# A change to a kernel

A Trainium2 kernel in raw Bass. Each change is traced through the code before it is run; then its result is given, and at the end why.

## The inputs

From the reference program:

~~~python
kernel_name = 'mk_conv_preact_d1_conv_nhwc768_8fdda3'
_drawn_inputs = setup_inputs
def setup_inputs(seed: int = 0):
    np.random.seed(seed)
    _w = jnp.asarray
    def _rec_inputs():
        import jax
        import jax.numpy as jnp
        _gk = jax.random.key(seed)
        x = 7.572e-06 + 1 * jax.random.normal(jax.random.fold_in(_gk, 1), (64, 14, 14, 768), jnp.float32)
        return x
    x = _rec_inputs()
    def _L0_conv_setup():
        import jax, jax.numpy as jnp
        import numpy as np
        B, H, W = (64, 14, 14)
        DIM, NH, LORA = (768, 12, 4)
        HD = DIM // NH
        key = jax.random.key(seed)
        ks = jax.random.split(key, 12)
        s = 0.02
        return {'x': jax.random.normal(ks[0], (B, H, W, DIM), dtype=jnp.float32), 'qkv_w': jax.random.normal(ks[1], (3 * DIM, DIM), dtype=jnp.float32) * s, 'qkv_b': jax.random.normal(ks[2], (3 * DIM,), dtype=jnp.float32) * s, 'proj_w': jax.random.normal(ks[3], (DIM, DIM), dtype=jnp.float32) * s, 'proj_b': jax.random.normal(ks[4], (DIM,), dtype=jnp.float32) * s, 'la_q': jax.random.normal(ks[5], (LORA, DIM), dtype=jnp.float32) * s, 'lb_q': jax.random.normal(ks[6], (DIM, LORA), dtype=jnp.float32) * s, 'la_v': jax.random.normal(ks[7], (LORA, DIM), dtype=jnp.float32) * s, 'lb_v': jax.random.normal(ks[8], (DIM, LORA), dtype=jnp.float32) * s, 'rel_pos_h': jax.random.normal(ks[9], (2 * H - 1, HD), dtype=jnp.float32) * s, 'rel_pos_w': jax.random.normal(ks[10], (2 * W - 1, HD), dtype=jnp.float32) * s}
    _L0_conv_all = _L0_conv_setup()
    _L0_conv_in = {k: v for k, v in _L0_conv_all.items() if k in ('qkv_w', 'qkv_b', 'proj_w', 'proj_b', 'la_q', 'lb_q', 'la_v', 'lb_v', 'rel_pos_h', 'rel_pos_w', )}
    del _L0_conv_all
    return {
        "x": x,
        "L0_conv_qkv_w": _L0_conv_in["qkv_w"],
        "L0_conv_qkv_b": _L0_conv_in["qkv_b"],
        "L0_conv_proj_w": _L0_conv_in["proj_w"],
        "L0_conv_proj_b": _L0_conv_in["proj_b"],
        "L0_conv_la_q": _L0_conv_in["la_q"],
        "L0_conv_lb_q": _L0_conv_in["lb_q"],
        "L0_conv_la_v": _L0_conv_in["la_v"],
        "L0_conv_lb_v": _L0_conv_in["lb_v"],
        "L0_conv_rel_pos_h": _L0_conv_in["rel_pos_h"],
        "L0_conv_rel_pos_w": _L0_conv_in["rel_pos_w"],
    }
def setup_inputs(seed=0):
    import zlib
    import numpy as np
    out = dict(_drawn_inputs(seed))
    spreads = {}
    factors = {'L0_conv_qkv_b': 5.121,
     'L0_conv_proj_b': 2.778,
     'L0_conv_la_q': 8.0,
     'L0_conv_lb_q': 8.0,
     'L0_conv_la_v': 8.0,
     'L0_conv_lb_v': 8.0,
     'L0_conv_rel_pos_h': 8.0,
     'L0_conv_rel_pos_w': 8.0}
    for name, (base, spread) in spreads.items():
        noise = np.random.default_rng([zlib.crc32(name.encode()), seed]).standard_normal(out[name].shape)
        drawn = base * np.exp(spread * noise) if base else spread * noise
        out[name] = jnp.asarray(drawn.astype(out[name].dtype))
    for name, factor in factors.items():
        out[name] = (out[name] * factor).astype(out[name].dtype)
    return out
~~~

## The kernel

This version passes the check below. Parts that the changes do not touch are left out, as marked.

~~~python
from contextlib import ExitStack
import concourse.bass as bass
from concourse import mybir
F32 = mybir.dt.float32
F16 = mybir.dt.float16
U32 = mybir.dt.uint32
ALU = mybir.AluOpType
ACT = mybir.ActivationFunctionType
AX = mybir.AxisListType
RMAX = bass.bass_isa.ReduceOp.max
B, H, W, C = 64, 14, 14, 768
NH, HD = 12, 64
LORA = 4
GROUPS = 32
EPS = 1e-5
PAIRS = B // 2
TOK = H * W
HALF = TOK // 2
NT = 2 * TOK
CT = C // 128
HP = NH // 2
GP = C // GROUPS // CT
SW = H * 2 * HP
RC = 3
RCH = (H + RC - 1) // RC
REL_ONE = 4096.0
REL_EXP = float(8.0 / REL_ONE)
SCALE = HD ** -0.5
PHASE1 = [("Q", 0, 0), ("S", 1, 5, 1), ("T", 1, 5, 0), ("N", 1, 5, 1), ("P", 1, 4, 1),
          ("Q", 0, 1), ("Q", 0, 2), ("P", 1, 5, 0), ("T", 1, 5, 1), ("Q", 0, 3), ("P", 1, 5, 1), ("Q", 0, 4),
          ("Q", 0, 5), ("Y", 1, 0), ("R", 0, 0), ("Y", 1, 1), ("Z", 1, 0), ("R", 0, 1),
          ("Y", 1, 2), ("Z", 1, 1), ("R", 0, 2), ("Y", 1, 3), ("Z", 1, 2), ("R", 0, 3), ("R", 0, 4),
          ("K", 0, 0), ("Z", 1, 3), ("Y", 1, 4), ("Y", 1, 5), ("Z", 1, 4),
          ("S", 0, 0, 0), ("N", 0, 0, 0), ("V", 0, 0), ("Z", 1, 5), ("VX", 0, 0)]
NEXT = {
    "pe": [("", "X0 X1", "", "X2"), ("", "X3 X4", "", "X5"), ("", "G0", "", "G1"), ("", "", "", ""), ("", "", "", "")],
    "act": [("", "X0 X1", "", "X2"), ("", "X3 X4", "", "X5"), ("", "", "", "G1"), ("", "H0", "", ""),
            ("H1", "H2", "", "")],
    "dve": [("", "", "X0 X1", "X2"), ("", "", "X3 X4", "X5 M0"), ("", "G0", "", "G1"), ("H0", "", "H1", ""),
# ... lines 40 to 43 left out
    for hp in range(1, HP):
# ... lines 45 to 54 left out
MIDDLE = PHASE1 + phase2("pe")
ACT_ORDER = PHASE1 + phase2("act")
DVE_ORDER = [PHASE1[1], PHASE1[0]] + PHASE1[2:] + phase2("dve")
RING_KINDS = ("Q", "K", "V", "VX", "R", "Y", "Z", "X", "G")
RING_STEPS = [s for s in MIDDLE if s[0] in RING_KINDS]
PER_PAIR = {"Q": 6, "K": 6, "V": 6, "VX": 6, "R": RCH, "Y": 6, "Z": 6, "X": 6, "G": 2}
def ring_bank(step):
    n = RING_STEPS.index(step)
    return (n + (n >= RING_STEPS.index(("Q", 0, 2))) + (n >= RING_STEPS.index(("Q", 0, 4)))) % 3
def ring_before(order, before, n):
    bank = ring_bank(order[n])
    for s in reversed(order[:n]):
        if s[0] in RING_KINDS and ring_bank(s) == bank:
            return s, 0
    for s in reversed(before):
        if s[0] in RING_KINDS and ring_bank(s) == bank:
            return s, 1
    return None, 0
class Turn:
    def __init__(self, q, par, half):
        self.q, self.par, self.half = q, par, half
    def of(self, old):
        if old == 0:
            return self
        if self.par == 0:
            return Turn(self.q - old, 1, self.half - (1 if old == 1 else 0))
        return Turn(self.q - old, 0, self.half + (1 if old == -1 else 0))
def wait(eng, sem, per, q, k):
    if isinstance(q, int):
        if per * q + k > 0:
            eng.wait_ge(sem, per * q + k)
    else:
        eng.wait_ge(sem, q * per + k)
def walk(eng, steps, middle, loop_pairs):
    first = [s for s in middle if s[1] != 1]
    last = [s for s in middle if s[1] != -1]
    lead = [s for s in middle if s[1] == -1]
    tail = [s for s in middle if s[1] == 1]
    steps("lead", lead, [], Turn(-1, 1, -1))
    steps("first", first, lead, Turn(0, 0, 0))
    with eng.Fori(0, loop_pairs // 2) as it:
        steps("loop", middle, middle, Turn(it * 2 + 1, 1, it))
        steps("loop", middle, middle, Turn(it * 2 + 2, 0, it + 1))
    n = loop_pairs + 1
    steps("last", last, middle, Turn(n, n % 2, n // 2))
    steps("tail", tail, last, Turn(n + 1, (n + 1) % 2, (n + 1) // 2))
def build(nc, x, qkv_w, qkv_b, proj_w, proj_b, la_q, lb_q, la_v, lb_v, rel_h, rel_w, out, pairs=PAIRS):
    V, A, T, G = nc.vector, nc.scalar, nc.tensor, nc.gpsimd
    with ExitStack() as keep:
        def sb(stack, name, shape, dt):
            return stack.enter_context(nc.sbuf_tensor(name, shape, dt))
# ... lines 106 to 110 left out
        ident = sb(keep, "ident", [128, 128], F32)
# ... lines 112 to 121 left out
        x_in = [keep.enter_context(nc.semaphore(f"x_in{i}")) for i in range(2)]
# ... lines 123 to 126 left out
def prepare(nc, g):
    V, A, T, G, sb = g["V"], g["A"], g["T"], g["G"], g["sb"]
    w_hi, w_lo, rt_hi, rt_lo, onehot = g["w_hi"], g["w_lo"], g["rt_hi"], g["rt_lo"], g["onehot"]
    ident, gmean, bias, pw, inv = g["ident"], g["gmean"], g["bias"], g["pw"], g["inv"]
    NR = 2 * H - 1
    with ExitStack() as own:
# ... lines 133 to 145 left out
        ring = own.enter_context(nc.psum_tensor("prep_ring", [128, 4, 512], F32))
        lora_ps = own.enter_context(nc.psum_tensor("lora_ps", [128, 4, 512], F32))
        sem = lambda name: own.enter_context(nc.semaphore(name))
# ... lines 149 to 154 left out
        turned, hi_made, lo_made = sem("turned"), sem("hi_made"), sem("lo_made")
# ... lines 156 to 159 left out
        @block.sync
        def _(sp):
            sp.dma_start(la[:, 0, :], g["la_q"]).then_inc(lora_in, 16)
            sp.dma_start(la[:, 1, :], g["la_v"]).then_inc(lora_in, 16)
            sp.dma_start(lbT[:, 0, :], g["lb_q"].rearrange("c r -> r c"),
                         allow_slow_non_contiguous=True).then_inc(lora_in, 16)
            sp.dma_start(lbT[:, 1, :], g["lb_v"].rearrange("c r -> r c"),
                         allow_slow_non_contiguous=True).then_inc(lora_in, 16)
            for i, src in ((0, g["qkv_w"][0:C]), (1, g["qkv_w"][C:2 * C]), (3, g["proj_w"]),
                           (2, g["qkv_w"][2 * C:3 * C])):
                sp.dma_start(stage[:, CT * i:CT * i + CT, :],
                             src.rearrange("(j p) c -> p j c", p=128)).then_inc(w_in[i], 16)
            sp.dma_start(g["x_sb"][:, 0], g["x_rows"][0]).then_inc(g["x_in"][0], 16)
        @block.scalar
        def _(act):
            act.dma_start(bias[:, 0:18], g["qkv_b"].rearrange("(j p) -> p j", p=128),
                          allow_slow_non_contiguous=True).then_inc(small_in, 16)
            act.dma_start(bias[:, 18:24], g["proj_b"].rearrange("(j p) -> p j", p=128),
                          allow_slow_non_contiguous=True).then_inc(small_in, 16)
            for copy in range(2):
                act.dma_start(rel[:, 0, copy, :], g["rel_h"]).then_inc(small_in, 16)
                act.dma_start(rel[:, 1, copy, :], g["rel_w"]).then_inc(small_in, 16)
            act.wait_ge(scaled, 1)
            for n, (grp, t, j0) in enumerate(turns):
                act.wait_ge(turned, n + 1)
                A.activation(w_hi[:, t, 128 * j0:128 * j0 + 384], ring[:, n % 4, 0:384], ACT.Copy,
                             scale=inv[:, grp:grp + 1]).then_inc(hi_made, 1)
            act.wait_ge(rel_ps_done, 1)
            for ax in range(2):
                A.activation(rel16[:, 0, ax, :], lora_ps[:, ax, 0:TOK], ACT.Copy,
                             scale=inv[:, 4:5]).then_inc(rel_hi_made, 1)
        @block.gpsimd
        def _(pool):
            count = [0]
            def step(ins):
                count[0] += 1
                ins.then_inc(pool_step, 1)
                pool.wait_ge(pool_step, count[0])
            step(G.memset(ident[:, :], 0.0))
            step(G.affine_select(out=ident[:, :], in_=ident[:, :], compare_op=ALU.not_equal, fill=1.0, base=0,
                                 pattern=[[-1, 128]], channel_multiplier=1))
            step(G.memset(gmean[:, :], 1.0 / GP))
            view = gmean[:, :].rearrange("p (a b) -> p a b", b=GP)
            step(G.affine_select(out=view, in_=view, compare_op=ALU.is_ge, fill=0.0, base=0,
                                 pattern=[[-GP, 128 // GP], [0, GP]], channel_multiplier=1))
            step(G.affine_select(out=view, in_=view, compare_op=ALU.is_ge, fill=0.0, base=GP - 1,
                                 pattern=[[GP, 128 // GP], [0, GP]], channel_multiplier=-1))
            step(G.memset(pick[:, :, :], 0.0))
            step(G.affine_select(out=pick[:, :, :], in_=pick[:, :, :], compare_op=ALU.not_equal, fill=1.0,
                                 base=1 - H, pattern=[[-1, H], [1, H]], channel_multiplier=1))
            step(G.memset(onehot[:, :], 0.0))
            for quad in range(4):
                view = onehot[:, :].rearrange("p (h w) -> p h w", h=H)
                pattern = [[-1, H], [0, W]] if quad % 2 == 0 else [[0, H], [-1, W]]
                for part in range(2):
                    step(G.affine_select(out=view, in_=view, compare_op=ALU.not_equal, fill=REL_ONE,
                                         base=-(32 * quad + 16 * part), pattern=pattern, channel_multiplier=1))
            step(G.memset(mask[:, :], 0.0))
            for at in range(16, 128, 16):
                step(G.affine_select(out=mask[:, :], in_=mask[:, :], compare_op=ALU.is_ge,
                                     fill=float(at // 16 % 2), base=at - 1, pattern=[[0, 1]],
                                     channel_multiplier=-1))
            G.memset(mx[:, :], 0.0).then_inc(consts_made, 1)
            pool.wait_ge(maxima, 1)
            G.partition_all_reduce(top[:, :], mx[:, :], 128, RMAX).then_inc(reduced, 1)
        @block.vector
        def _(dve):
            count = [0]
            def step(ins):
                count[0] += 1
                ins.then_inc(dve_step, 1)
                dve.wait_ge(dve_step, count[0])
# ... lines 232 to 235 left out
            def maximum(i):
                V.tensor_reduce(mx[:, i:i + 1], stage[:, CT * i:CT * i + CT, :], AX.XY, ALU.max,
                                apply_absolute_value=True)
# ... lines 239 to 259 left out
            step(V.tensor_tensor(mx[:, 0:3], mx[:, 0:3], bmx[:, 0:3], ALU.max))
            V.tensor_scalar(mx[:, :], mx[:, :], 1e-30, None, ALU.max).then_inc(maxima, 1)
            dve.wait_ge(reduced, 1)
            step(V.tensor_tensor(pw[:, :].bitcast(U32), top[:, :].bitcast(U32), expo[:, :], ALU.bitwise_and))
# ... lines 264 to 275 left out
            for n, (grp, t, j0) in enumerate(turns):
                dve.wait_ge(hi_made, n + 1)
                V.scalar_tensor_tensor(w_lo[:, t, 128 * j0:128 * j0 + 384], ring[:, n % 4, 0:384],
                                       inv[:, grp:grp + 1], w_hi[:, t, 128 * j0:128 * j0 + 384],
                                       ALU.mult, ALU.subtract).then_inc(lo_made, 1)
            for ax in range(2):
                dve.wait_ge(rel_hi_made, ax + 1)
                V.scalar_tensor_tensor(rel16[:, 1, ax, :], lora_ps[:, ax, 0:TOK], inv[:, 4:5],
                                       rel16[:, 0, ax, :], ALU.mult, ALU.subtract).then_inc(rel_lo_made, 1)
            dve.wait_ge(rel_lo_made, 2)
            for part, table in enumerate((rt_hi, rt_lo)):
# ... lines 287 to 291 left out
        @block.tensor
        def _(pe):
            pe.wait_ge(lora_in, 16 * 4)
            for n, j in enumerate(lora_tiles):
                if n >= 2:
                    pe.wait_ge(merged, n - 1)
                which, jj = n // CT, n % CT
                for half in range(2):
                    last = T.matmul(lora_ps[:, 2 * (n % 2) + half, 0:384],
                                    lbT[:, which, 128 * jj:128 * jj + 128],
                                    la[:, which, 384 * half:384 * half + 384], start=True, stop=True)
                last.then_inc(lora_done, 1)
            pe.wait_ge(merged, 12)
            pe.wait_ge(small_in, 16 * 6)
            pe.wait_ge(pool_step, 7)
            for ax in range(2):
                last = T.matmul(lora_ps[:, ax, 0:TOK], rel[:, ax, :, :].rearrange("r c d -> r (c d)"),
                                pick[:, :, :].rearrange("r a b -> r (a b)"), start=True, stop=True)
            last.then_inc(rel_ps_done, 1)
            pe.wait_ge(w_in[1], 16)
            pe.wait_ge(w_in[3], 16)
            for n, (grp, t, j0) in enumerate(turns):
                if n >= 4:
                    pe.wait_ge(lo_made, n - 3)
                for i in range(3):
                    if grp < 3:
                        src = stage[:, j0 + i, :].rearrange("p (a b) -> p b a", b=CT)[:, t, :]
                    else:
                        src = stage[:, j0 + i, 128 * t:128 * t + 128]
                    last = T.transpose(ring[:, n % 4, 128 * i:128 * i + 128], src, ident[:, :])
                last.then_inc(turned, 1)
def attend(nc, g, pairs):
    V, A, T, G, sb = g["V"], g["A"], g["T"], g["G"], g["sb"]
    w_hi, w_lo, rt_hi, rt_lo = g["w_hi"], g["w_lo"], g["rt_hi"], g["rt_lo"]
    onehot = g["onehot"]
    ident, gmean, bias = g["ident"], g["gmean"], g["bias"]
# ... lines 328 to 331 left out
    with ExitStack() as own:
        S = lambda name, shape, dt: sb(own, name, shape, dt)
        sem = lambda name: own.enter_context(nc.semaphore(name))
# ... lines 335 to 337 left out
        q_hi = S("q_hi", [128, HP, NT], F16)
        q_lo = S("q_lo", [128, HP, NT], F16)
        qw_hi = S("qw_hi", [128, HP, W, 2 * H], F16)
        qw_lo = S("qw_lo", [128, HP, W, 2 * H], F16)
        k_hi = S("k_hi", [128, 2, NT], F16)
        k_lo = S("k_lo", [128, 2, NT], F16)
        rel_sb = S("rel_sb", [128, HP, NT], F16)
        rel_q = S("rel_q", [128, HP, NT], F16)
        rel_part = S("rel_part", [128, 2, RC * SW], F16)
        vT = S("vT", [128, 2, NT], F32)
        v_hi = S("v_hi", [HALF, 2, 4, 128], F16)
        v_lo = S("v_lo", [HALF, 2, 4, 128], F16)
        prob = S("prob", [HALF, 2, 2, 2, TOK], F32)
        pT_hi = S("pT_hi", [HALF, 2, 2, 2 * TOK], F16)
        pT_lo = S("pT_lo", [HALF, 2, 2, 2 * TOK], F16)
        o_hi = S("o_hi", [128, HP, NT], F16)
        o_lo = S("o_lo", [128, HP, NT], F16)
        yT = S("yT", [128, 2, NT], F32)
        y_sb = S("y_sb", [HALF, 2, 4, 128], F32)
        row_max = S("row_max", [HALF, 2, 4], F32)
        neg_max = S("neg_max", [HALF, 2, 4], F32)
        row_sum = S("row_sum", [HALF, 2, 4], F32)
        row_inv = S("row_inv", [HALF, 2, 4], F32)
        stats = S("stats", [128, 2, CT, 6], F32)
        mean_var = S("mean_var", [128, 2, 2], F32)
        mean = S("mean", [128, 2], F32)
        spread = S("spread", [128, 2], F32)
        var_eps = S("var_eps", [128, 2], F32)
        rstd = S("rstd", [128, 2], F32)
        minus_half = S("minus_half", [128, 2], F32)
        ring = own.enter_context(nc.psum_tensor("ring", [128, 3, 512], F32))
        score = own.enter_context(nc.psum_tensor("score", [128, 2, 512], F32))
        pT = own.enter_context(nc.psum_tensor("pT", [128, 2, 512], F32))
        o_ps = own.enter_context(nc.psum_tensor("o_ps", [128, 512], F32))
        y_out = [sem("y_out0"), sem("y_out1")]
        rel_copied = sem("rel_copied")
        y_sb_free = sem("y_sb_free")
        done = {k: sem(f"done_{k}") for k in RING_KINDS}
        read = {k: sem(f"read_{k}") for k in RING_KINDS}
        hi_made = {k: sem(f"hi_made_{k}") for k in ("Q", "K", "VX", "R")}
        scores_done, neg_max_made, exps_done, probs_ready = (
            sem("scores_done"), sem("neg_max_made"), sem("exps_done"), sem("probs_ready"))
        pT_done, pT_hi_made, pT_lo_made = sem("pT_done"), sem("pT_hi_made"), sem("pT_lo_made")
        pv_done, o_hi_made, o_lo_made = sem("pv_done"), sem("o_hi_made"), sem("o_lo_made")
        row_max_made, row_inv_made = sem("row_max_made"), sem("row_inv_made")
        minus_half_made = sem("minus_half_made")
        stats_made, dev_made, rstd_made = sem("stats_made"), sem("dev_made"), sem("rstd_made")
        group_in, normed, xn_hi_made, xn_lo_made = sem("group_in"), sem("normed"), sem("xn_hi_made"), sem("xn_lo_made")
        block = own.enter_context(nc.Block())
        @block.sync
        def _(sp):
            def load(turn):
                q = turn.q
                if not (isinstance(q, int) and q < 2):
                    wait(sp, read["Z"], 6, q - 2, 6)
                sp.dma_start(x_sb[:, turn.par], x_rows[q]).then_inc(x_in[turn.par], 16)
            def store(turn, m):
                wait(sp, read["Z"], 6, turn.q, m + 1)
                sp.dma_start(out_rows[turn.q][:, :, 128 * m:128 * m + 128],
                             y_sb[:, m % 2]).then_inc(y_out[m % 2], 16)
            def copy_rel(turn):
                wait(sp, read["R"], RCH, turn.q, RCH)
                for head in range(2):
                    for ax in range(2):
                        at = 64 * head + 32 * ax
                        sp.dma_start(rel_q[at:at + 32],
                                     rel_sb[64 * ax + 32 * head:64 * ax + 32 * head + 32]).then_inc(rel_copied, 16)
            def steps(phase, order, before, turn):
                if phase not in ("lead", "first"):
                    for m in range(3):
                        store(turn.of(1), m)
                if phase not in ("lead", "tail"):
                    copy_rel(turn)
                if phase not in ("lead", "first"):
                    for m in range(3, 6):
                        store(turn.of(1), m)
                if phase not in ("lead", "last", "tail"):
                    load(turn.of(-1))
                if phase not in ("lead", "tail"):
                    if phase != "first":
                        for slot in range(2):
                            wait(sp, y_out[slot], 48, turn.q, 0)
                    sp.sem_inc(y_sb_free, 1)
            walk(sp, steps, MIDDLE, pairs - 2)
            for slot in range(2):
                sp.wait_ge(y_out[slot], 16 * 3 * pairs)
        @block.tensor
        def _(pe):
            def steps(phase, order, before, turn):
                for n, step in enumerate(order):
                    kind, old, k = step[:3]
                    t = turn.of(old)
                    if kind in RING_KINDS:
                        bank = ring_bank(step)
                        s, ago = ring_before(order, before, n)
                        if s is not None:
                            wait(pe, read[s[0]], PER_PAIR[s[0]], turn.q - ago - s[1], s[2] + 1)
                    if kind in ("Q", "K", "V"):
                        j = CT * "QKV".index(kind) + k
                        for c in range(CT):
                            if kind == "Q" and k == 0 and c % 2 == 0:
                                wait(pe, xn_lo_made, 3, t.q, c // 2 + 1)
                            for part, (w, xx) in enumerate(((w_hi, xn_hi), (w_hi, xn_lo), (w_lo, xn_hi))):
                                last = T.matmul(ring[:, bank, 0:NT], w[:, c, 128 * j:128 * j + 128],
# ... lines 442 to 444 left out
                    elif kind == "VX":
                        wait(pe, read["V"], 6, t.q, k + 1)
                        for i in range(4):
                            last = T.transpose(ring[0:HALF, bank, 128 * i:128 * i + 128],
                                               vT[:, k % 2, HALF * i:HALF * i + HALF], ident[:, :])
                        last.then_inc(done[kind], 1)
                    elif kind == "R":
                        if k == 0:
                            wait(pe, read["Q"], 6, t.q, 6)
                        T.matmul(ring[:, bank, 0:2], w_hi[:, 0, 0:128], w_hi[:, 0, 0:2], start=True, stop=True)
                        for i, row in enumerate(range(RC * k, min(RC * k + RC, H))):
# ... lines 456 to 467 left out
                    elif kind == "S":
                        unit = 2 * k + step[3]
                        if unit == 0:
                            wait(pe, rel_copied, 64, t.q, 64)
                        wait(pe, read["K"], 6, t.q, k + 1)
                        wait(pe, exps_done, 12, t.q, unit)
                        c0 = TOK * step[3]
                        keys = slice(c0, c0 + TOK)
                        for half in range(2):
                            qs = slice(c0 + HALF * half, c0 + HALF * half + HALF)
                            to = slice(TOK * half, TOK * half + TOK)
                            for part, (qq, kk) in enumerate(((q_hi, k_hi[:, k % 2, keys]), (q_lo, k_hi[:, k % 2, keys]),
                                                             (q_hi, k_lo[:, k % 2, keys]), (rel_q, onehot))):
                                for head in range(2):
                                    rows = slice(64 * head, 64 * head + 64)
                                    last = T.matmul(score[0:HALF, head, to], qq[rows, k, qs], kk[rows, :],
                                                    start=(part == 0), stop=(part == 3))
                        last.then_inc(scores_done, 1)
                    elif kind == "T":
                        unit = 2 * k + step[3]
                        wait(pe, probs_ready, 12, t.q, unit + 1)
                        wait(pe, pT_lo_made, 12, t.q, unit)
                        for head in range(2):
                            for kh in range(2):
                                for half in range(2):
                                    at = TOK * kh + HALF * half
                                    last = T.transpose(pT[0:HALF, head, at:at + HALF],
                                                       prob[:, step[3], head, half, HALF * kh:HALF * kh + HALF],
                                                       ident[0:HALF, 0:HALF])
                        last.then_inc(pT_done, 1)
                    elif kind == "P":
                        unit = 2 * k + step[3]
                        wait(pe, pT_lo_made, 12, t.q, unit + 1)
                        wait(pe, read["VX"], 6, t.q, k + 1)
                        if step[3] == 0:
                            wait(pe, o_lo_made, 6, t.q, k)
                        c0 = TOK * step[3]
                        for kh in range(2):
                            for part, (vv, pp) in enumerate(((v_hi, pT_hi), (v_hi, pT_lo), (v_lo, pT_hi))):
                                for head in range(2):
                                    rows = slice(64 * head, 64 * head + 64)
                                    last = T.matmul(o_ps[rows, c0:c0 + TOK], vv[:, k % 2, 2 * step[3] + kh, rows],
                                                    pp[:, step[3], head, TOK * kh:TOK * kh + TOK],
                                                    start=(kh == 0 and part == 0), stop=(kh == 1 and part == 2))
                        last.then_inc(pv_done, 1)
                    elif kind == "Y":
                        if k == 0:
                            wait(pe, o_lo_made, 6, t.q, 6)
                        j = 3 * CT + k
                        for c in range(HP):
                            for part, (w, oo) in enumerate(((w_hi, o_hi), (w_hi, o_lo), (w_lo, o_hi))):
                                last = T.matmul(ring[:, bank, 0:NT], w[:, c, 128 * j:128 * j + 128], oo[:, c, :],
                                                start=(c == 0 and part == 0), stop=(c == HP - 1 and part == 2))
                        last.then_inc(done[kind], 1)
                    elif kind == "Z":
                        wait(pe, read["Y"], 6, t.q, k + 1)
                        for i in range(4):
                            last = T.transpose(ring[0:HALF, bank, 128 * i:128 * i + 128],
                                               yT[:, k % 2, HALF * i:HALF * i + HALF], ident[:, :])
                        last.then_inc(done[kind], 1)
                    elif kind == "X":
                        if k == 0:
                            wait(pe, x_in[t.par], 16, t.half, 16)
                        for i in range(4):
                            src = x_sb[:, t.par, i, :].rearrange("p (a b) -> p b a", b=CT)[:, k, :]
                            last = T.transpose(ring[:, bank, HALF * i:HALF * i + HALF], src, ident[0:HALF, 0:HALF])
                        last.then_inc(done[kind], 1)
                    elif kind == "G":
                        wait(pe, group_in, 2, t.q, k + 1)
                        src = mean_var[:, :, 0] if k == 0 else spread[:, :]
                        T.matmul(ring[:, bank, 0:2], gmean[:, :], src, start=True, stop=True).then_inc(done[kind], 1)
            walk(pe, steps, MIDDLE, pairs - 2)
        @block.scalar
        def _(act):
            def steps(phase, order, before, turn):
                for step in order:
# ... lines 544 to 546 left out
                    if kind in ("Q", "K"):
                        wait(act, done[kind], 6, t.q, k + 1)
                        j = CT * "QK".index(kind) + k
                        to = q_hi[:, k, :] if kind == "Q" else k_hi[:, k % 2, :]
# ... lines 551 to 555 left out
                    elif kind == "V":
                        wait(act, done[kind], 6, t.q, k + 1)
                        A.activation(vT[:, k % 2, :], ring[:, bank, 0:NT], ACT.Copy).then_inc(read["V"], 1)
                    elif kind == "VX":
                        wait(act, done[kind], 6, t.q, k + 1)
                        if not (phase == "first" and k < 2):
                            wait(act, pv_done, 12, t.q, 2 * k - 2)
                        A.activation(v_hi[:, k % 2].rearrange("p a b -> p (a b)"), ring[0:HALF, bank, :],
                                     ACT.Copy).then_inc(hi_made[kind], 1)
                    elif kind == "R":
                        wait(act, done[kind], RCH, t.q, k + 1)
                        wait(act, read["R"], RCH, t.q, max(k - 1, 0))
                        n = SW * min(RC, H - RC * k)
                        A.activation(rel_part[:, k % 2, 0:n], ring[:, bank, 0:n], ACT.Copy,
                                     scale=rel_hi_scale[:, :]).then_inc(hi_made[kind], 1)
                    elif kind == "N":
                        unit = 2 * k + step[3]
                        wait(act, neg_max_made, 12, t.q, unit + 1)
                        for i in range(4):
                            head, half = i // 2, i % 2
                            last = A.activation(prob[:, step[3], head, half, :],
                                                score[0:HALF, head, TOK * half:TOK * half + TOK], ACT.Exp,
                                                bias=neg_max[:, step[3], i:i + 1], scale=exp_scale[0:HALF, :],
                                                accum_out=row_sum[:, step[3], i:i + 1])
                        last.then_inc(exps_done, 1)
                    elif kind == "T":
                        unit = 2 * k + step[3]
                        wait(act, pT_done, 12, t.q, unit + 1)
                        if not (phase == "first" and unit < 2):
                            wait(act, pv_done, 12, t.q, unit - 1)
                        A.activation(pT_hi[:, step[3]], pT[0:HALF, :, 0:2 * TOK], ACT.Copy).then_inc(pT_hi_made, 1)
                    elif kind == "P" and step[3] == 1:
                        wait(act, pv_done, 12, t.q, 2 * k + 2)
                        A.activation(o_hi[:, k, :], o_ps[:, 0:NT], ACT.Identity,
                                     bias=bias[:, 2 * CT + k:2 * CT + k + 1]).then_inc(o_hi_made, 1)
                    elif kind == "Y":
                        wait(act, done[kind], 6, t.q, k + 1)
                        if k >= 2:
                            wait(act, done["Z"], 6, t.q, k - 1)
                        A.activation(yT[:, k % 2, :], ring[:, bank, 0:NT], ACT.Identity,
                                     bias=bias[:, 3 * CT + k:3 * CT + k + 1],
                                     scale=y_scale[:, :]).then_inc(read["Y"], 1)
                    elif kind == "X":
                        wait(act, done[kind], 6, t.q, k + 1)
                        if k == 0:
                            wait(act, xn_lo_made, 3, t.q, 0)
                        A.activation(xT[:, k, :], ring[:, bank, 0:NT], ACT.Copy).then_inc(read["X"], 1)
                    elif kind == "H":
                        wait(act, normed, 3, t.q, k + 1)
                        two = slice(2 * k, 2 * k + 2)
                        A.activation(xn_hi[:, t.par, two], xT[:, two, :], ACT.Copy).then_inc(xn_hi_made, 1)
            walk(act, steps, ACT_ORDER, pairs - 2)
        @block.gpsimd
        def _(pool):
            def steps(phase, order, before, turn):
                for step in order:
                    if step[0] == "G" and step[2] == 1:
                        t = turn.of(step[1])
                        wait(pool, read["G"], 2, t.q, 2)
                        G.tensor_tensor(rstd[:, :], var_eps[:, :], minus_half[:, :], ALU.pow).then_inc(rstd_made, 1)
                    elif step[0] == "H":
                        t = turn.of(step[1])
                        wait(pool, xn_hi_made, 3, t.q, step[2] + 1)
                        two = slice(2 * step[2], 2 * step[2] + 2)
                        G.tensor_tensor(xn_lo[:, t.par, two], xT[:, two, :], xn_hi[:, t.par, two],
                                        ALU.subtract).then_inc(xn_lo_made, 1)
            G.memset(minus_half[:, :], -0.5).then_inc(minus_half_made, 1)
            pool.wait_ge(minus_half_made, 1)
            walk(pool, steps, ACT_ORDER, pairs - 2)
        @block.vector
        def _(dve):
            def steps(phase, order, before, turn):
                for n, step in enumerate(order):
                    kind, old, k = step[:3]
                    t = turn.of(old)
                    bank = ring_bank(step) if kind in RING_KINDS else 0
# ... lines 632 to 642 left out
                    elif kind == "VX":
                        wait(dve, hi_made[kind], 6, t.q, k + 1)
                        V.tensor_tensor(v_lo[:, k % 2].rearrange("p a b -> p (a b)"), ring[0:HALF, bank, :],
                                        v_hi[:, k % 2].rearrange("p a b -> p (a b)"),
                                        ALU.subtract).then_inc(read[kind], 1)
                    elif kind == "R":
                        wait(dve, hi_made[kind], RCH, t.q, k + 1)
# ... lines 650 to 663 left out
                    elif kind == "S":
                        unit = 2 * k + step[3]
                        wait(dve, scores_done, 12, t.q, unit + 1)
                        V.tensor_reduce(row_max[:, step[3], :],
                                        score[0:HALF, :, 0:2 * TOK].rearrange("p a (b k) -> p a b k", b=2),
                                        AX.X, ALU.max).then_inc(row_max_made, 1)
                        wait(dve, row_max_made, 12, t.q, unit + 1)
                        V.tensor_scalar(neg_max[:, step[3], :], row_max[:, step[3], :], neg_scale[0:HALF, :], None,
                                        ALU.mult).then_inc(neg_max_made, 1)
                    elif kind == "N":
                        unit = 2 * k + step[3]
                        wait(dve, exps_done, 12, t.q, unit + 1)
                        V.reciprocal(row_inv[:, step[3], :], row_sum[:, step[3], :]).then_inc(row_inv_made, 1)
                        wait(dve, row_inv_made, 12, t.q, unit + 1)
                        for i in range(4):
                            pr = prob[:, step[3], i // 2, i % 2, :]
                            last = V.tensor_scalar(pr, pr, row_inv[:, step[3], i:i + 1], None, ALU.mult)
                        last.then_inc(probs_ready, 1)
                    elif kind == "T":
                        unit = 2 * k + step[3]
                        wait(dve, pT_hi_made, 12, t.q, unit + 1)
                        V.tensor_tensor(pT_lo[:, step[3]], pT[0:HALF, :, 0:2 * TOK], pT_hi[:, step[3]],
                                        ALU.subtract).then_inc(pT_lo_made, 1)
                    elif kind == "P" and step[3] == 1:
                        wait(dve, o_hi_made, 6, t.q, k + 1)
                        V.scalar_tensor_tensor(o_lo[:, k, :], o_ps[:, 0:NT], bias[:, 2 * CT + k:2 * CT + k + 1],
                                               o_hi[:, k, :], ALU.add, ALU.subtract).then_inc(o_lo_made, 1)
                    elif kind == "Z":
                        wait(dve, done[kind], 6, t.q, k + 1)
                        if k >= 2:
                            wait(dve, y_out[k % 2], 48, t.q, 16 * (k // 2))
                        else:
# ... lines 696 to 698 left out
                    elif kind == "X":
                        wait(dve, read["X"], 6, t.q, k + 1)
                        for image in range(2):
                            V.bn_stats(stats[:, image, k, :],
                                       xT[:, k, TOK * image:TOK * image + TOK]).then_inc(stats_made, 1)
                    elif kind == "M":
                        wait(dve, stats_made, 12, t.q, 12)
# ... lines 706 to 708 left out
                    elif kind == "G" and k == 0:
                        wait(dve, done["G"], 2, t.q, 1)
                        V.tensor_copy(mean[:, :], ring[:, bank, 0:2]).then_inc(read["G"], 1)
                        wait(dve, read["G"], 2, t.q, 1)
                        V.tensor_tensor(spread[:, :], mean_var[:, :, 0], mean[:, :], ALU.subtract).then_inc(dev_made, 1)
                        wait(dve, dev_made, 2, t.q, 1)
                        V.tensor_tensor(spread[:, :], spread[:, :], spread[:, :], ALU.mult).then_inc(dev_made, 1)
                        wait(dve, dev_made, 2, t.q, 2)
                        V.tensor_tensor(spread[:, :], spread[:, :], mean_var[:, :, 1], ALU.add).then_inc(group_in, 1)
                    elif kind == "G":
                        wait(dve, done["G"], 2, t.q, 2)
                        V.tensor_scalar(var_eps[:, :], ring[:, bank, 0:2], EPS, None, ALU.add).then_inc(read["G"], 1)
                    elif kind == "H":
                        if k == 0:
                            wait(dve, rstd_made, 1, t.q, 1)
                        for image in range(2):
                            part = xT[:, 2 * k:2 * k + 2, TOK * image:TOK * image + TOK]
                            last = V.tensor_scalar(part, part, mean[:, image:image + 1], rstd[:, image:image + 1],
                                                   ALU.subtract, ALU.mult)
                        last.then_inc(normed, 1)
            walk(dve, steps, DVE_ORDER, pairs - 2)
_INS = ["x", "L0_conv_qkv_w", "L0_conv_qkv_b", "L0_conv_proj_w", "L0_conv_proj_b", "L0_conv_la_q",
        "L0_conv_lb_q", "L0_conv_la_v", "L0_conv_lb_v", "L0_conv_rel_pos_h", "L0_conv_rel_pos_w"]
def kernel(**inputs):
    import numpy as np
    import concourse.bacc as bacc
    from concourse.bass_utils import run_bass_kernel_spmd
    nc = bacc.Bacc("TRN2", target_bir_lowering=False, num_devices=1)
    arrays, args = {}, []
    for name in _INS:
        a = np.ascontiguousarray(inputs[name])
        arrays[f"in_{name}"] = a
        args.append(nc.dram_tensor(f"in_{name}", a.shape, mybir.dt.from_np(a.dtype), kind="ExternalInput").ap())
    args.append(nc.dram_tensor("out_0", (B, H, W, C), F32, kind="ExternalOutput").ap())
# ... lines 743 to 746 left out
~~~

## The check

Each version is built for the chip and then run in the instruction-level simulator with its race detector on. The run must end, and the outputs must be finite and agree with the reference within bounds. A version can fail by a data race, a semaphore race, a deadlock, NaN or inf, wrong values, a read of memory that it has not written, or a refusal by the build. The simulator fills memory that was never written with NaN and refuses most reads of bytes that still belong to an earlier tile.

## Change 1, to the kernel above

~~~diff
--- before.py
+++ after.py
@@ -16,6 +16,8 @@
 PAIRS = B // 2
 TOK = H * W
 HALF = TOK // 2
+ROWS = 112
+KEYS = 128
 NT = 2 * TOK
 CT = C // 128
 HP = NH // 2
@@ -27,7 +29,7 @@
 REL_EXP = float(8.0 / REL_ONE)
 SCALE = HD ** -0.5
 PHASE1 = [("Q", 0, 0), ("S", 1, 5, 1), ("T", 1, 5, 0), ("N", 1, 5, 1), ("P", 1, 4, 1),
-          ("Q", 0, 1), ("Q", 0, 2), ("P", 1, 5, 0), ("T", 1, 5, 1), ("Q", 0, 3), ("P", 1, 5, 1), ("Q", 0, 4),
+          ("Q", 0, 1), ("Q", 0, 2), ("P", 1, 5, 0), ("T", 1, 5, 1), ("Q", 0, 3), ("Q", 0, 4), ("P", 1, 5, 1),
           ("Q", 0, 5), ("Y", 1, 0), ("R", 0, 0), ("Y", 1, 1), ("Z", 1, 0), ("R", 0, 1),
           ("Y", 1, 2), ("Z", 1, 1), ("R", 0, 2), ("Y", 1, 3), ("Z", 1, 2), ("R", 0, 3), ("R", 0, 4),
           ("K", 0, 0), ("Z", 1, 3), ("Y", 1, 4), ("Y", 1, 5), ("Z", 1, 4),
@@ -344,15 +346,15 @@
         rel_sb = S("rel_sb", [128, HP, NT], F16)
         rel_q = S("rel_q", [128, HP, NT], F16)
         rel_part = S("rel_part", [128, 2, RC * SW], F16)
-        vT = S("vT", [128, 2, NT], F32)
+        vT = S("vT_yT", [128, 2, NT], F32)
+        yT = vT
         v_hi = S("v_hi", [HALF, 2, 4, 128], F16)
         v_lo = S("v_lo", [HALF, 2, 4, 128], F16)
         prob = S("prob", [HALF, 2, 2, 2, TOK], F32)
-        pT_hi = S("pT_hi", [HALF, 2, 2, 2 * TOK], F16)
-        pT_lo = S("pT_lo", [HALF, 2, 2, 2 * TOK], F16)
+        split = S("split", [ROWS, 2, 2, 2, 2, 2, KEYS], F16)
+        turned = S("turned", [128, 2, 2, 2, 2, 2, ROWS], F16)
         o_hi = S("o_hi", [128, HP, NT], F16)
         o_lo = S("o_lo", [128, HP, NT], F16)
-        yT = S("yT", [128, 2, NT], F32)
         y_sb = S("y_sb", [HALF, 2, 4, 128], F32)
         row_max = S("row_max", [HALF, 2, 4], F32)
         neg_max = S("neg_max", [HALF, 2, 4], F32)
@@ -367,7 +369,6 @@
         minus_half = S("minus_half", [128, 2], F32)
         ring = own.enter_context(nc.psum_tensor("ring", [128, 3, 512], F32))
         score = own.enter_context(nc.psum_tensor("score", [128, 2, 512], F32))
-        pT = own.enter_context(nc.psum_tensor("pT", [128, 2, 512], F32))
         o_ps = own.enter_context(nc.psum_tensor("o_ps", [128, 512], F32))
         y_out = [sem("y_out0"), sem("y_out1")]
         rel_copied = sem("rel_copied")
@@ -375,9 +376,10 @@
         done = {k: sem(f"done_{k}") for k in RING_KINDS}
         read = {k: sem(f"read_{k}") for k in RING_KINDS}
         hi_made = {k: sem(f"hi_made_{k}") for k in ("Q", "K", "VX", "R")}
-        scores_done, neg_max_made, exps_done, probs_ready = (
-            sem("scores_done"), sem("neg_max_made"), sem("exps_done"), sem("probs_ready"))
-        pT_done, pT_hi_made, pT_lo_made = sem("pT_done"), sem("pT_hi_made"), sem("pT_lo_made")
+        scores_done, neg_max_made, exps_done = sem("scores_done"), sem("neg_max_made"), sem("exps_done")
+        head0_hi_made, head1_hi_made, split_made = sem("head0_hi_made"), sem("head1_hi_made"), sem("split_made")
+        split_zeroed, sp_go = sem("split_zeroed"), sem("sp_go")
+        turned_in = [sem("turned_in0"), sem("turned_in1")]
         pv_done, o_hi_made, o_lo_made = sem("pv_done"), sem("o_hi_made"), sem("o_lo_made")
         row_max_made, row_inv_made = sem("row_max_made"), sem("row_inv_made")
         minus_half_made = sem("minus_half_made")
@@ -402,7 +404,15 @@
                         at = 64 * head + 32 * ax
                         sp.dma_start(rel_q[at:at + 32],
                                      rel_sb[64 * ax + 32 * head:64 * ax + 32 * head + 32]).then_inc(rel_copied, 16)
+            def turn_probs(turn, hp, image):
+                wait(sp, split_made, 12, turn.q, 2 * hp + image + 1)
+                sp.sem_inc(sp_go, 1)
+                sp.dma_start_transpose(turned[:, image].rearrange("p a b c d r -> p (a b c d) r"),
+                                       split[:, image].rearrange("r a b c d k -> r (a b c d k)")).then_inc(turned_in[image], 16)
             def steps(phase, order, before, turn):
+                if phase not in ("lead", "first"):
+                    for image in range(2):
+                        turn_probs(turn.of(1), HP - 1, image)
                 if phase not in ("lead", "first"):
                     for m in range(3):
                         store(turn.of(1), m)
@@ -418,6 +428,9 @@
                         for slot in range(2):
                             wait(sp, y_out[slot], 48, turn.q, 0)
                     sp.sem_inc(y_sb_free, 1)
+                    for hp in range(HP - 1):
+                        for image in range(2):
+                            turn_probs(turn, hp, image)
             walk(sp, steps, MIDDLE, pairs - 2)
             for slot in range(2):
                 sp.wait_ge(y_out[slot], 16 * 3 * pairs)
@@ -483,31 +496,19 @@
                                     last = T.matmul(score[0:HALF, head, to], qq[rows, k, qs], kk[rows, :],
                                                     start=(part == 0), stop=(part == 3))
                         last.then_inc(scores_done, 1)
-                    elif kind == "T":
-                        unit = 2 * k + step[3]
-                        wait(pe, probs_ready, 12, t.q, unit + 1)
-                        wait(pe, pT_lo_made, 12, t.q, unit)
-                        for head in range(2):
-                            for kh in range(2):
-                                for half in range(2):
-                                    at = TOK * kh + HALF * half
-                                    last = T.transpose(pT[0:HALF, head, at:at + HALF],
-                                                       prob[:, step[3], head, half, HALF * kh:HALF * kh + HALF],
-                                                       ident[0:HALF, 0:HALF])
-                        last.then_inc(pT_done, 1)
                     elif kind == "P":
                         unit = 2 * k + step[3]
-                        wait(pe, pT_lo_made, 12, t.q, unit + 1)
+                        wait(pe, turned_in[step[3]], 96, t.q, 16 * k + 16)
                         wait(pe, read["VX"], 6, t.q, k + 1)
                         if step[3] == 0:
                             wait(pe, o_lo_made, 6, t.q, k)
                         c0 = TOK * step[3]
                         for kh in range(2):
-                            for part, (vv, pp) in enumerate(((v_hi, pT_hi), (v_hi, pT_lo), (v_lo, pT_hi))):
+                            for part, (vv, pp) in enumerate(((v_hi, 0), (v_hi, 1), (v_lo, 0))):
                                 for head in range(2):
                                     rows = slice(64 * head, 64 * head + 64)
                                     last = T.matmul(o_ps[rows, c0:c0 + TOK], vv[:, k % 2, 2 * step[3] + kh, rows],
-                                                    pp[:, step[3], head, TOK * kh:TOK * kh + TOK],
+                                                    turned[0:HALF, step[3], pp, head, :, kh, 0:HALF],
                                                     start=(kh == 0 and part == 0), stop=(kh == 1 and part == 2))
                         last.then_inc(pv_done, 1)
                     elif kind == "Y":
@@ -580,10 +581,14 @@
                         last.then_inc(exps_done, 1)
                     elif kind == "T":
                         unit = 2 * k + step[3]
-                        wait(act, pT_done, 12, t.q, unit + 1)
+                        wait(act, row_inv_made, 12, t.q, unit + 1)
                         if not (phase == "first" and unit < 2):
                             wait(act, pv_done, 12, t.q, unit - 1)
-                        A.activation(pT_hi[:, step[3]], pT[0:HALF, :, 0:2 * TOK], ACT.Copy).then_inc(pT_hi_made, 1)
+                        for half in range(2):
+                            last = A.activation(split[0:HALF, step[3], 0, 0, half, :, 0:HALF],
+                                                prob[:, step[3], 0, half, :].rearrange("p (a k) -> p a k", a=2),
+                                                ACT.Copy, scale=row_inv[:, step[3], half:half + 1])
+                        last.then_inc(head0_hi_made, 1)
                     elif kind == "P" and step[3] == 1:
                         wait(act, pv_done, 12, t.q, 2 * k + 2)
                         A.activation(o_hi[:, k, :], o_ps[:, 0:NT], ACT.Identity,
@@ -604,6 +609,7 @@
                         wait(act, normed, 3, t.q, k + 1)
                         two = slice(2 * k, 2 * k + 2)
                         A.activation(xn_hi[:, t.par, two], xT[:, two, :], ACT.Copy).then_inc(xn_hi_made, 1)
+            act.wait_ge(split_zeroed, 1)
             walk(act, steps, ACT_ORDER, pairs - 2)
         @block.gpsimd
         def _(pool):
@@ -619,6 +625,7 @@
                         two = slice(2 * step[2], 2 * step[2] + 2)
                         G.tensor_tensor(xn_lo[:, t.par, two], xT[:, two, :], xn_hi[:, t.par, two],
                                         ALU.subtract).then_inc(xn_lo_made, 1)
+            G.memset(split[:, :, :, :, :, :, :].rearrange("r s a b c d k -> r (s a b c d k)"), 0.0).then_inc(split_zeroed, 1)
             G.memset(minus_half[:, :], -0.5).then_inc(minus_half_made, 1)
             pool.wait_ge(minus_half_made, 1)
             walk(pool, steps, ACT_ORDER, pairs - 2)
@@ -675,15 +682,22 @@
                         wait(dve, exps_done, 12, t.q, unit + 1)
                         V.reciprocal(row_inv[:, step[3], :], row_sum[:, step[3], :]).then_inc(row_inv_made, 1)
                         wait(dve, row_inv_made, 12, t.q, unit + 1)
-                        for i in range(4):
-                            pr = prob[:, step[3], i // 2, i % 2, :]
-                            last = V.tensor_scalar(pr, pr, row_inv[:, step[3], i:i + 1], None, ALU.mult)
-                        last.then_inc(probs_ready, 1)
+                        for half in range(2):
+                            last = V.tensor_scalar(split[0:HALF, step[3], 0, 1, half, :, 0:HALF],
+                                                   prob[:, step[3], 1, half, :].rearrange("p (a k) -> p a k", a=2),
+                                                   row_inv[:, step[3], 2 + half:3 + half], None, ALU.mult)
+                        last.then_inc(head1_hi_made, 1)
                     elif kind == "T":
                         unit = 2 * k + step[3]
-                        wait(dve, pT_hi_made, 12, t.q, unit + 1)
-                        V.tensor_tensor(pT_lo[:, step[3]], pT[0:HALF, :, 0:2 * TOK], pT_hi[:, step[3]],
-                                        ALU.subtract).then_inc(pT_lo_made, 1)
+                        for head in (1, 0):
+                            wait(dve, head1_hi_made if head else head0_hi_made, 12, t.q, unit + 1)
+                            for half in range(2):
+                                last = V.scalar_tensor_tensor(
+                                    split[0:HALF, step[3], 1, head, half, :, 0:HALF],
+                                    prob[:, step[3], head, half, :].rearrange("p (a k) -> p a k", a=2),
+                                    row_inv[:, step[3], 2 * head + half:2 * head + half + 1],
+                                    split[0:HALF, step[3], 0, head, half, :, 0:HALF], ALU.mult, ALU.subtract)
+                        last.then_inc(split_made, 1)
                     elif kind == "P" and step[3] == 1:
                         wait(dve, o_hi_made, 6, t.q, k + 1)
                         V.scalar_tensor_tensor(o_lo[:, k, :], o_ps[:, 0:NT], bias[:, 2 * CT + k:2 * CT + k + 1],
@@ -726,6 +740,7 @@
                             last = V.tensor_scalar(part, part, mean[:, image:image + 1], rstd[:, image:image + 1],
                                                    ALU.subtract, ALU.mult)
                         last.then_inc(normed, 1)
+            dve.wait_ge(split_zeroed, 1)
             walk(dve, steps, DVE_ORDER, pairs - 2)
 _INS = ["x", "L0_conv_qkv_w", "L0_conv_qkv_b", "L0_conv_proj_w", "L0_conv_proj_b", "L0_conv_la_q",
         "L0_conv_lb_q", "L0_conv_la_v", "L0_conv_lb_v", "L0_conv_rel_pos_h", "L0_conv_rel_pos_w"]
~~~

### Trace

1. Hunks in order.
 - `ROWS=112`, `KEYS=128` are added.
 - `PHASE1` moves ("Q",0,4) ahead of ("P",1,5,1).
 - `vT` and `yT` become one SBUF buffer.
 - `pT_hi`/`pT_lo` give way to `split` [112,2,2,2,2,2,128] and `turned` [128,2,2,2,2,2,112].
 - The PSUM tensor `pT` goes.
 - Semaphores `probs_ready` and `pT_*` go; `head0_hi_made`, `head1_hi_made`, `split_made`, `split_zeroed`, `sp_go`, `turned_in[2]` arrive.
 - SP gains `turn_probs`: pair 5 of the old turn first, pairs 0..4 of the current turn last.
 - PE loses its T branch, and P reads `turned`.
 - ACT's T writes the head 0 high part into `split`.
 - Pool zeroes `split`, and ACT and DVE wait for that.
 - DVE's N writes the head 1 high part; DVE's T writes both low parts.

2. The ring. P is not in `RING_KINDS`, so `RING_STEPS` keeps its order and `ring_bank` is unchanged. Moving Q(0,4) before P(1,5,1) reorders PE, ACT and DVE alike, since all three take `PHASE1`. No cycle appears from it.

3. Does the shared `vT`/`yT` collide? Near the end of `PHASE1` the order is Y(1,4) slot 0, Y(1,5) slot 1, Z(1,4), ..., V(0,0) slot 0, Z(1,5), VX(0,0). ACT writes V(0,0) after `done["V"]`. That increment sits on a PE matmul issued after Z(1,4), and the Trainium skill on TensorE says matmuls start and complete in program order, so slot 0 has been read. V(0,1) comes after Z(1,5) on PE, which covers slot 1. In the other direction, Y(1,0) and Y(1,1) follow every VX of their pair on PE. The ACT writes themselves are in one queue. `done["Y"]` and `done["V"]` carry the order.

4. Shapes of the transpose. `split[:, image]` flattens to [112, 2048], since 2·2·2·2·128 = 2048. `turned[:, image]` is [128, 16, 112]. Each of 16 blocks is 112 by 128 of 2-byte elements: the partition count is a multiple of 16, the destination is SBUF and the issuer is SP. All transposes are on that one stream, so the two-stream corruption warning does not apply. The P operand `turned[0:98, image, pp, head, :, kh, 0:98]` has 2·98 = 196 columns, matching `o_ps[rows, c0:c0+196]`, with keys on partitions as `v_hi` has them.

5. Unwritten bytes. Rows 98..111 and keys 98..127 of `split` are read by the transpose. The Pool memset covers the whole tensor, and `act.wait_ge(split_zeroed, 1)` and the DVE twin precede all writes; SP follows `split_made`. Every byte of `turned` that P reads comes after `turned_in`.

6. Values. High is fp16(prob·row_inv); low is prob·row_inv minus high. `prob` stays unnormalised and is read by ACT and DVE only. ACT T waits `row_inv_made` unit+1. ACT N(k+1, image) rewrites `prob` after `neg_max_made`, which DVE makes after its S step. On the printed part S(5,1) follows T(4,1) only if phase2 ends that way; those lines are left out.

7. Counts and progress. `turned_in[image]` gets 6·16 = 96 per pair; P waits 96q + 16k + 16. `split_made` is 12 per pair, and SP waits 2·hp+image+1. SP's order is old pair 5, stores 0..2, `copy_rel`, stores 3..5, load, `y_sb_free`, pairs 0..4. P(5,·) precedes Y and Z, so the pair 5 transposes at the head of the step fit. "lead" does none, "tail" does pair 5 only. `sp_go` reaches 384 and nobody waits on it. No cycle is seen in the printed lines.

8. Reuse of `turned`. Transpose (k, image) overwrites what P(k-1, image) reads. It follows `split_made` of unit u = 2k+image, whose head 0 part follows ACT's `wait(act, pv_done, 12, t.q, unit - 1)`, meaning P units up to u-2 are complete, which is P(k-1, image). That also keeps two transposes of one image from sharing `turned_in` in flight.

9. Reuse of `split`, the other side. Transpose (k-1, image) reads all of `split[:, image]`, and the wait for its own count, `turned_in[image]`, is PE's in P(k-1, image). ACT's head 0 write is behind `pv_done`, so it is ordered. What orders DVE's head 1 write in N? That code is `wait(dve, exps_done, 12, t.q, unit + 1)`, a reciprocal, `row_inv_made`, then `V.tensor_scalar(split[0:HALF, step[3], 0, 1, half, ...)`. No `pv_done` or `turned_in` wait is there, so the order must come through `exps_done` or an earlier wait of DVE.

10. Take unit 11, N(1,5,1), in `PHASE1`. The write is to `split[:, 1, 0, 1]`; the earlier reader is transpose (4,1), observed by P(1,4,1). PE order is Q(0,0), S(1,5,1), then P(1,4,1). So `scores_done` for unit 11 fires from a step before P(4,1), and carries nothing about `turned_in[1]` ≥ 80.
 - ACT before N(5,1) runs T(5,0), unit 10, waiting `pv_done` ≥ 9 in the pair: units 0..8, the last being P(4,0). P(4,0) waits `turned_in[0]`, not `turned_in[1]`.
 - DVE before N(5,1) runs S(5,1), Q(0,0), T(5,0); T(5,0) rests on that same `pv_done` 9.
 - SP issues (4,0) then (4,1) with no wait between them on completion. The Trainium skill on DMA says DMAs through the same engine are not ordered, and only the full semaphore count shows that one has finished.
 So nothing orders the read by transpose (4,1) before DVE's write for unit 11.

11. Could an earlier path to P(4,1) exist? Ring waits on PE carry reads of ring banks into PE, not P. DVE's P(4,1) branch comes after N(5,1) in `DVE_ORDER`. ACT's P(4,1) branch likewise follows its N(5,1). None closes it. T on DVE adds a second case: its head 1 low write waits only `head1_hi_made`, before the `head0_hi_made` that carries `pv_done`. N(0,0) of the next pair is different: P(1,5,0) precedes S(0,0,0) on PE, so that one is ordered.

12. Removed blocks. The PE T branch took `probs_ready` and `pT_lo_made` waits with it; their buffers are gone too. In the passing version N on DVE wrote `prob` in place; now it writes a buffer that a DMA reads, and no wait was added with it.

13. SBUF grows by 15360 − 9408 = 5952 bytes per partition; the full total cannot be formed from the printed lines.

14. Weighing. Shapes, zeroing, counts and the shared `vT` hold. The one open place is DVE's head 1 write to `split` in N(k, 1) against the transpose of unit (k-1, 1), unordered on every schedule by the printed waits. The forecast is a data race.

Verdict before the run: it fails with a data race (chance of passing: 9 in 100).

### Result

The version failed with a data race.

~~~text
RaceCondition: Single-core race (core 0)
WRITE(split) without proper synchronization with prior op READ(split) that updates turned_in0 to 16, but this WRITE only waited on turned_in0 >= 0. The prior op is SDMA packets on HWDGE queue of SP (qSPDynamicHW) engines 0,1,2,3,4,5,6,7,8,9,10,11,12,13,14,15 (#14 on engine 0).
Prior Instruction I-730 :  SP DmaTransposeAnt out=[dt.float16@turned_set:[[3584, 128], [112, 16], [1, 112]]] in=[dt.float16@split_set:[[4096, 112], [1, 2048]]] tile_src_rows=16 tile_src_cols=128  update:S[turned_in0]+=16
Current Instruction I-7192 : DVE TensorScalarPtr wait:S[row_inv_made]>=3 out=[dt.float16@split_set+512:[[4096, 98], [128, 2], [1, 98]]] in=[dt.float32@prob_set+392:[[1568, 98], [1, 196]], dt.float32@row_inv_set+2:[[8, 98], [1, 1]]] op0=AluOpType.mult reverse0=False op1=AluOpType.bypass reverse1=False apply_transpose=False is_tensor_scalar_addr=False is_scalar_tensor_tensor=False is_tensor_tensor_scan=False negate_second_output=False 
Prior Instruction Traceback:
  File
~~~

## Trying a fix

Step 9 found it: DVE's `row_inv_made>=3` write at `split_set+512` is unit 2, N(1, 0), head 1, and waits for no part of transpose (0, 0), which takes `turned_in0` to 16. The traceback is cut. The write needs the previous same-image transpose complete; that wait also covers step 11's low write.

~~~diff
--- before.py
+++ after.py
@@ -683,4 +683,5 @@
                         V.reciprocal(row_inv[:, step[3], :], row_sum[:, step[3], :]).then_inc(row_inv_made, 1)
                         wait(dve, row_inv_made, 12, t.q, unit + 1)
+                        wait(dve, turned_in[step[3]], 96, t.q, 16 * k)
                         for half in range(2):
                             last = V.tensor_scalar(split[0:HALF, step[3], 0, 1, half, :, 0:HALF],
~~~

Per image, 96q + 16k counts every transpose before (k, image), so both DVE writes of head 1 follow its last read; ACT's head 0 write keeps `pv_done`. The next increment needs `split_made`, which DVE raises after this wait, so the count is stable. A deadlock would need DVE's N(k, image) ahead of its T(k-1, image), which the order in `PHASE1` makes unlikely. The left-out schedule and a fault the first one hid remain the risks. Chance of passing: 85 in 100.

The patched version passed the check.

The pass confirms the added order and that step 13's space total fits; the patched version was not run on a chip. The patch cures the fault. It gives up DVE's head 1 write during a transpose of the same image, and DVE's later steps stand behind the same wait in its queue. ACT needs no wait. "A deadlock would need" is too narrow: SP's stores and `y_sb_free` also stand before the transposes of pairs 0..4. Its order for T(k-1, image) leaned on left-out lines.

## Why change 1 failed

The deciding rule comes from the race message, a write must be ordered after the earlier read, and from the Trainium skill on DMA: only the full increment shows that the transfer has finished. Before the change, N scaled `prob` in place and no DMA read it.

A run on the chip could give wrong values: DVE may overwrite rows still being read and put wrong probabilities in `turned` (not run).

The trace in hindsight. The forecast was right. Step 9 decided it: no `pv_done` or `turned_in` wait stands before DVE's head 1 write.

Step 14, "The one open place is DVE's head 1 write to `split` in N(k, 1)", is false: the reported write is N(1, 0), image 0.

Step 11, "T on DVE adds a second case", is false for the worked unit 11: DVE's P(1,4,1) stands before T(1,5,1) and waits `o_hi_made`, which follows `pv_done` through P(4,1). For most other units phase2 decides. The patched version covers them, since its wait in N precedes the same unit's T on DVE: T waits `head1_hi_made`, which N raises in the same queue.

Step 14's "on every schedule" stretched unit 11 over left-out phase2 lines; step 6 also leaned on them. The pass settles the doubts about shapes, space and `vT` for this check.

Step 12, "their buffers are gone too", is false for `prob`: it stays declared, and ACT and DVE still read it. `pT`, `pT_hi` and `pT_lo` did go.

To carry over. When a change makes a step write a buffer that a DMA reads, check each write of that buffer for a path, direct or through other engines, from the DMA's full completion count. A wait on one writer (here ACT's `pv_done`) covers another writer only where that one is ordered after it, as DVE's head 0 low write is through `head0_hi_made`.
